# A change to a kernel

A Trainium2 kernel in Tile for eight cores. Each change is traced through the code before it is run; then its result is given, and at the end why.

## The inputs

From the reference program:

~~~python
kernel_name = 'mk_adj_preln_d2_adj_r2_c30c23'
~~~

The reference program's inputs, by name, type and shape, before any split over the cores:

~~~text
x: bfloat16 [8, 1024, 128]
adj: bfloat16 [1024, 1024]
L0_gnn_W: bfloat16 [128, 128]
L0_gnn_b_lin: bfloat16 [128]
L0_gnn_b: bfloat16 [128]
L1_gnn_Wc: bfloat16 [128, 128]
L1_gnn_bc: bfloat16 [128]
L1_gnn_g1: bfloat16 [128]
L1_gnn_be1: bfloat16 [128]
L1_gnn_Wq: bfloat16 [128, 128]
L1_gnn_Wk: bfloat16 [128, 128]
L1_gnn_Wv: bfloat16 [128, 128]
L1_gnn_Wo: bfloat16 [128, 128]
L1_gnn_bo: bfloat16 [128]
L1_gnn_g2: bfloat16 [128]
L1_gnn_be2: bfloat16 [128]
L1_gnn_W1: bfloat16 [128, 256]
L1_gnn_b1: bfloat16 [256]
L1_gnn_W2: bfloat16 [256, 128]
L1_gnn_b2: bfloat16 [128]
L1_gnn_g3: bfloat16 [128]
L1_gnn_be3: bfloat16 [128]
~~~

## The kernel

This version passes the check below.

~~~python
from concourse import bass, mybir
from concourse.masks import make_identity
from concourse.libnrt import ArmIdentity
from concourse.replica_groups import get_dma_mask_from_physical
BF = mybir.dt.bfloat16
F32 = mybir.dt.float32
I32 = mybir.dt.int32
AF = mybir.ActivationFunctionType
ALU = mybir.AluOpType
P = 128
NT = 8
N = 1024
D = 128
H = 4
EPS = 1e-5
L0_SHIFT = 50.0
CHEB_STEPS = 4
RHO = 0.6
WARM = 11
LAG = 4
REP = 32
POOL_MASKS = (8, 13, 18, 23)
CHUNKS = ((0, 4), (4, 2), (6, 2))
def input_shard_spec():
    return {"x": (("core_a", "core_b", "hbm"), None, None)}
def kernel(tc, ins, outs):
    nc = tc.nc
    out = outs[0]
    with (
        tc.tile_pool(name="const", bufs=1) as cp,
        tc.tile_pool(name="work", bufs=2) as wp,
        tc.tile_pool(name="prob", bufs=8) as pp,
        tc.tile_pool(name="small", bufs=4) as sp,
        tc.tile_pool(name="psS", bufs=2, space=bass.MemoryType.PSUM) as psS,
        tc.tile_pool(name="psB", bufs=3, space=bass.MemoryType.PSUM) as psB,
        tc.tile_pool(name="psE", bufs=1, space=bass.MemoryType.PSUM) as psE,
    ):
        def S_ps(dt=F32):
            return psS.tile([P, 1024], dt, name="ps_s", tag="s")
        def S_1(shape, dt=F32):
            return S_ps(dt)[:, 0 : shape[1]]
        def B_ps(shape=(P, 512), dt=F32):
            return psB.tile(list(shape), dt, name="ps_b", tag="b")
        def E_ps(shape=(P, 512), dt=F32):
            return psE.tile(list(shape), dt, name="ps_e", tag="e")
        def const(name, shape, dt=BF):
            return cp.tile(list(shape), dt, name=name)
        x_sb = const("x_sb", [P, NT, D])
        for c, (t0, nb) in enumerate(CHUNKS):
            eng = nc.scalar if c == 0 else nc.sync
            eng.dma_start(out=x_sb[:, t0 : t0 + nb], in_=ins["x"][0, t0 * P : (t0 + nb) * P].rearrange("(p t) d -> p t d", t=nb))
        nc.scalar.preload_act_table_set("natural_log_exp_and_others")
        ident = const("ident", [P, P])
        make_identity(nc, ident[:])
        ones = const("ones", [P, P])
        nc.vector.memset(ones[:], 1.0)
        wide = const("wide", [P, 512])
        nc.vector.memset(wide[:], 0.0)
        ps = E_ps()
        for _ in range(WARM):
            nc.tensor.matmul(ps[:], lhsT=ones[:], rhs=wide[:], start=True, stop=True)
        def keep_warm(ps, n):
            for _ in range(n):
                nc.tensor.matmul(ps[:, 0:512], lhsT=ones[:], rhs=wide[:], start=True, stop=True)
        W0 = const("W0", [P, D])
        nc.sync.dma_start(out=W0[:], in_=ins["L0_gnn_W"][:, :])
        def col(name, key):
            n = ins[key].shape[0] // P
            raw = const(name + "_raw", [P, n])
            nc.sync.dma_start(out=raw[:], in_=ins[key][:].rearrange("(t p) -> p t", p=P))
            t = const(name, [P, n], F32)
            nc.gpsimd.tensor_copy(out=t[:], in_=raw[:])
            return t
        def row(name, key):
            t = const(name, [P, D])
            nc.sync.dma_start(out=t[:], in_=ins[key][:].partition_broadcast(P))
            return t
        A = const("A", [P, NT, N])
        for t in range(NT):
            nc.sync.dma_start(out=A[:, t], in_=ins["adj"][t * P : (t + 1) * P, :])
            if t == 0:
                blin_c = col("blin_c", "L0_gnn_b_lin")
        blin_r = row("blin_r", "L0_gnn_b_lin")
        b_r = row("b_r", "L0_gnn_b")
        wts = {}
        for k in ("Wc", "Wq", "Wk", "Wv", "Wo"):
            wts[k] = const(k, [P, D])
            nc.sync.dma_start(out=wts[k][:], in_=ins["L1_gnn_" + k][:, :])
        bc_r = row("bc_r", "L1_gnn_bc")
        g1c = col("g1c", "L1_gnn_g1")
        be1c = col("be1c", "L1_gnn_be1")
        bo_c = col("bo_c", "L1_gnn_bo")
        g2c = col("g2c", "L1_gnn_g2")
        be2c = col("be2c", "L1_gnn_be2")
        W1 = const("W1", [P, 256])
        nc.sync.dma_start(out=W1[:], in_=ins["L1_gnn_W1"][:, :])
        W2 = const("W2", [P, 2, D])
        nc.sync.dma_start(out=W2[:], in_=ins["L1_gnn_W2"][:, :].rearrange("(t p) d -> p t d", p=P))
        b1c = col("b1c", "L1_gnn_b1")
        b2_r = row("b2_r", "L1_gnn_b2")
        g3_r = row("g3_r", "L1_gnn_g3")
        be3_r = row("be3_r", "L1_gnn_be3")
        onesf = const("onesf", [P, P], F32)
        nc.vector.memset(onesf[:], 1.0)
        mhalf = const("mhalf", [P, NT], F32)
        nc.vector.memset(mhalf[:], -0.5)
        sh_t = const("sh_t", [P, 1], F32)
        nc.vector.memset(sh_t[:], -L0_SHIFT)
        eps_t = const("eps_t", [P, 1], F32)
        nc.vector.memset(eps_t[:], EPS)
        def rsqrt_newton(r, var, nt):
            def t(name, dt=F32):
                return sp.tile([P, nt], dt, name=name, tag=f"{name}{nt}")
            ve = t("ve")
            nc.vector.tensor_scalar(out=ve[:], in0=var, scalar1=EPS, scalar2=None, op0=ALU.add)
            half = t("half", I32)
            nc.vector.tensor_scalar(out=half[:], in0=ve[:].bitcast(I32), scalar1=1, scalar2=None, op0=ALU.arith_shift_right)
            guess = t("guess", I32)
            nc.vector.tensor_scalar(out=guess[:], in0=half[:], scalar1=-1.0, scalar2=float(0x5F3759DF), op0=ALU.mult, op1=ALU.add)
            cur = guess[:].bitcast(F32)
            for k in range(3):
                sq = t("sq")
                nc.vector.tensor_tensor(out=sq[:], in0=cur, in1=cur, op=ALU.mult)
                w = t("w")
                nc.vector.scalar_tensor_tensor(out=w[:], in0=sq[:], scalar=-0.5, in1=ve[:], op0=ALU.mult, op1=ALU.mult)
                nxt = r if k == 2 else t("nxt")
                nc.vector.scalar_tensor_tensor(out=nxt[:], in0=w[:], scalar=1.5, in1=cur, op0=ALU.add, op1=ALU.mult)
                cur = nxt[:]
        def ln(dst, src, nt, rstd="act", sides=None):
            st = sp.tile([P, nt, 6], F32, name="st", tag=f"st{nt}")
            mv = sp.tile([P, nt, 2], F32, name="mv", tag=f"mv{nt}")
            for t in range(nt):
                nc.vector.bn_stats(out=st[:, t], in_=src(t))
            for t in range(nt):
                nc.vector.bn_aggr(out=mv[:, t], in_=st[:, t])
            r = sp.tile([P, nt], F32, name="r", tag=f"r{nt}")
            if rstd == "act":
                lv = sp.tile([P, nt], F32, name="lv", tag=f"lv{nt}")
                nc.scalar.activation(out=lv[:], in_=mv[:, :, 1], func=AF.Ln, bias=eps_t[:])
                nc.scalar.activation(out=r[:], in_=lv[:], func=AF.Exp, scale=-0.5)
            elif rstd == "newton":
                rsqrt_newton(r, mv[:, :, 1], nt)
            else:
                ve = sp.tile([P, nt], F32, name="ve", tag=f"ve{nt}")
                nc.vector.tensor_scalar(out=ve[:], in0=mv[:, :, 1], scalar1=EPS, scalar2=None, op0=ALU.add)
                nc.gpsimd.tensor_tensor(out=r[:], in0=ve[:], in1=mhalf[:, 0:nt], op=ALU.pow)
            sides = sides or (nc.vector,) * nt
            if nc.scalar in sides:
                nmr = sp.tile([P, nt], F32, name="nmr", tag=f"nmr{nt}")
                nc.vector.scalar_tensor_tensor(out=nmr[:], in0=mv[:, :, 0], scalar=-1.0, in1=r[:], op0=ALU.mult, op1=ALU.mult)
            for t in range(nt):
                if sides[t] is nc.scalar:
                    nc.scalar.activation(out=dst(t), in_=src(t), func=AF.Identity, scale=r[:, t : t + 1], bias=nmr[:, t : t + 1])
                else:
                    sides[t].tensor_scalar(out=dst(t), in0=src(t), scalar1=mv[:, t, 0:1], scalar2=r[:, t : t + 1],
                                           op0=ALU.subtract, op1=ALU.mult)
        def transposes(src, nt):
            ps = S_ps(BF)
            for t in range(nt):
                nc.tensor.transpose(ps[:, t * P : (t + 1) * P], src(t), ident[:])
            return ps[:, 0 : nt * P]
        def relu_to_cols(dst, ps, t0, nb, eng):
            o = dst[:, t0 * P : (t0 + nb) * P].rearrange("d (p t) -> d t p", t=nb)
            i = ps.rearrange("d (t p) -> d t p", t=nb)
            if eng is nc.scalar:
                nc.scalar.activation(out=o, in_=i, func=AF.Relu)
            else:
                nc.vector.tensor_scalar(out=o, in0=i, scalar1=0.0, scalar2=None, op0=ALU.max)
        sched = tc.manual_schedule(engines={mybir.EngineType.PE})
        sched.__enter__()
        xz = const("xz", [P, NT, D])
        xrT = const("xrT", [P, N])
        hT = [const(f"hT{k}", [P, 512]) for k in range(2)]
        V0 = const("V0", [P, NT, 129])
        nc.gpsimd.memset(V0[:, :, 128:129], 1.0)
        AT = const("AT", [P, NT, N])
        S = const("S", [P, NT, N])
        e = const("e", [P, NT])
        E = const("E", [P, NT, P])
        En = const("En", [P, NT, P])
        cs = const("cs", [P, 2], F32)
        mu4 = const("four_mu", [P, 1], F32)
        xb = const("xb", [P, NT, D], F32)
        y = const("y", [P, NT, D], F32)
        def transpose_A(t):
            ps = B_ps((P, N), BF)
            for j in range(NT):
                nc.tensor.transpose(ps[:, j * P : (j + 1) * P], A[:, t, j * P : (j + 1) * P], ident[:])
            src = ps[:].rearrange("p (j i) -> p j i", j=NT)
            dst = AT[:, :, t * P : (t + 1) * P]
            if t in (1, 4):
                nc.scalar.activation(out=dst, in_=src, func=AF.Copy)
            else:
                nc.vector.tensor_copy(out=dst, in_=src)
        def column_sums(t):
            for j in range(NT):
                nc.tensor.matmul(dps[:, 1, j], lhsT=A[:, t, j * P : (j + 1) * P], rhs=ones[:, 0:REP],
                                 start=(t == 0 and j == 0), stop=(t == NT - 1), skip_group_check=True)
        def row_sums(t):
            for j in range(NT):
                nc.tensor.matmul(dps[:, 0, t], lhsT=AT[:, j, t * P : (t + 1) * P], rhs=ones[:, 0:REP],
                                 start=False, stop=(j == NT - 1), skip_group_check=True)
        pes = []
        def l0_scores(m):
            ps = S_ps()
            for hf in range(2):
                nc.tensor.matmul(ps[:, hf * 512 : hf * 512 + 512], lhsT=hT[m // 4][:, (m % 4) * P : (m % 4 + 1) * P],
                                 rhs=hT[hf][:], start=True, stop=True)
            pe = pp.tile([P, N], BF, name="pe", tag="pe")
            nc.scalar.activation(out=pe[:], in_=ps[:], func=AF.Exp, bias=sh_t[:])
            pes.append(pe)
        def colsum(V, w):
            ps = B_ps((P, w))
            for t in range(NT):
                nc.tensor.matmul(ps[:], lhsT=ones[:], rhs=V(t), start=(t == 0), stop=(t == NT - 1))
            return ps
        for t0 in (0, 4):
            ln(lambda t: xz[:, t0 + t], lambda t: x_sb[:, t0 + t], 4,
               sides=(nc.vector, nc.vector, nc.gpsimd, nc.scalar) if t0 == 0 else (nc.vector, nc.gpsimd, nc.vector, nc.scalar))
        dps = E_ps((P, 2, NT, REP))
        def take_A(t):
            transpose_A(t)
            column_sums(t)
        take_A(0)
        take_A(1)
        for k, (t0, nb) in enumerate(CHUNKS):
            relu_to_cols(xrT, transposes(lambda t: xz[:, t0 + t], nb), t0, nb, nc.scalar if k == 1 else nc.vector)
            if k == 0:
                take_A(2)
        take_A(3)
        ps = S_ps()
        for hf in range(2):
            nc.tensor.matmul(ps[:, hf * 512 : hf * 512 + 512], lhsT=W0[:], rhs=xrT[:, hf * 512 : hf * 512 + 512], start=True, stop=True)
        nc.scalar.activation(out=hT[0][:], in_=ps[:, 0:512], func=AF.Identity, bias=blin_c[:])
        nc.vector.tensor_scalar(out=hT[1][:], in0=ps[:, 512:], scalar1=blin_c[:], scalar2=None, op0=ALU.add)
        take_A(4)
        take_A(5)
        l0_scores(0)
        take_A(6)
        l0_scores(1)
        take_A(7)
        l0_scores(2)
        for hf in range(2):
            ps = B_ps()
            for t in range(4):
                nc.tensor.matmul(ps[:, t * P : (t + 1) * P], lhsT=xrT[:, (hf * 4 + t) * P : (hf * 4 + t + 1) * P], rhs=W0[:], start=True, stop=True)
            src = ps[:].rearrange("p (t d) -> p t d", t=4)
            if hf == 0:
                nc.vector.tensor_copy(out=V0[:, 0:4, 0:128], in_=src)
            else:
                nc.scalar.activation(out=V0[:, 4:8, 0:128], in_=src, func=AF.Copy)
        l0_scores(3)
        for t in range(NT):
            row_sums(t)
        vs0 = const("vs0", [P, 129])
        ps = colsum(lambda t: V0[:, t], 129)
        nc.scalar.activation(out=vs0[:], in_=ps[:], func=AF.Copy)
        bb = const("bb", [P, D], F32)
        nc.gpsimd.tensor_tensor(out=bb[:], in0=blin_r[:], in1=b_r[:], op=ALU.add)
        nc.gpsimd.tensor_tensor(out=xb[:], in0=x_sb[:], in1=bb[:].unsqueeze(1).broadcast_to([P, NT, D]), op=ALU.add)
        def matvec(v, M):
            ps = E_ps((P, NT, REP))
            for j in range(NT):
                for i in range(NT):
                    nc.tensor.matmul(ps[:, i], lhsT=M[:, j, i * P : (i + 1) * P], rhs=v[:, j : j + 1].broadcast_to([P, REP]),
                                     start=(j == 0 and i == 0), stop=(j == NT - 1), skip_group_check=True)
                if j == 3:
                    yield
            return ps[:, :, 0]
        def eig():
            with tc.high_priority():
                dsb = sp.tile([P, 2, NT], F32, name="dsb", tag="dsb")
                nc.vector.tensor_copy(out=dsb[:], in_=dps[:, :, :, 0])
                ub = sp.tile([P, NT], BF, name="ub", tag="ub")
                nc.vector.tensor_tensor(out=ub[:], in0=dsb[:, 0], in1=dsb[:, 1], op=ALU.add)
                nc.vector.tensor_scalar(out=e[:], in0=dsb[:, 0], scalar1=0.0, scalar2=None, op0=ALU.is_equal)
            yield
            with tc.high_priority():
                tot = E_ps((P, NT))
                nc.tensor.matmul(tot[:], lhsT=ones[:], rhs=ub[:], start=True, stop=True)
                tr = sp.tile([P, 1], F32, name="tr", tag="tr")
                nc.vector.tensor_reduce(out=tr[:], in_=tot[:], axis=mybir.AxisListType.X, op=ALU.add)
                nc.vector.tensor_scalar(out=tr[:], in0=tr[:], scalar1=RHO / N, scalar2=1e-6, op0=ALU.mult, op1=ALU.max)
                nc.vector.reciprocal(out=cs[:, 0:1], in_=tr[:])
                nc.vector.tensor_scalar(out=cs[:, 1:2], in0=cs[:, 0:1], scalar1=2.0, scalar2=None, op0=ALU.mult)
                v_prev = ones[:, 0:NT]
                v_cur = sp.tile([P, NT], BF, name="vk", tag="vk")
                nc.vector.tensor_scalar(out=v_cur[:], in0=ub[:], scalar1=cs[:, 0:1], scalar2=None, op0=ALU.mult)
            yield
            for k in range(CHEB_STEPS):
                with tc.high_priority():
                    u = yield from matvec(v_cur, S)
                    if k < CHEB_STEPS - 1:
                        v_new = sp.tile([P, NT], BF, name="vk", tag="vk")
                        nc.vector.scalar_tensor_tensor(out=v_new[:], in0=u, scalar=cs[:, 1:2], in1=v_prev, op0=ALU.mult, op1=ALU.subtract)
                        v_prev, v_cur = v_cur[:], v_new
                yield
            with tc.high_priority():
                pr = sp.tile([P, 3, NT], F32, name="pr", tag="pr")
                us = sp.tile([P, NT], F32, name="us", tag="us")
                nc.vector.tensor_copy(out=us[:], in_=u)
                nc.vector.tensor_tensor(out=pr[:, 0], in0=v_cur[:], in1=v_cur[:], op=ALU.mult)
                nc.vector.tensor_tensor(out=pr[:, 1], in0=us[:], in1=v_cur[:], op=ALU.mult)
                nc.vector.tensor_tensor(out=pr[:, 2], in0=us[:], in1=us[:], op=ALU.mult)
                dots = E_ps((P, 3 * NT))
                nc.tensor.matmul(dots[:], lhsT=onesf[:], rhs=pr[:].rearrange("p a b -> p (a b)"), start=True, stop=True)
                dd = const("dd", [P, 3], F32)
                nc.vector.tensor_reduce(out=dd[:], in_=dots[:].rearrange("p (a b) -> p a b", a=3), axis=mybir.AxisListType.X, op=ALU.add)
                mu = const("mu", [P, 2], F32)
                nc.vector.reciprocal(out=mu[:, 0:1], in_=dd[:, 0:1])
                nc.vector.tensor_scalar(out=mu[:, 0:1], in0=mu[:, 0:1], scalar1=dd[:, 1:2], scalar2=2e-8, op0=ALU.mult, op1=ALU.add)
                nc.vector.reciprocal(out=mu[:, 1:2], in_=mu[:, 0:1])
                nc.vector.tensor_scalar(out=mu4[:], in0=mu[:, 1:2], scalar1=4.0, scalar2=None, op0=ALU.mult)
        eg = eig()
        step = lambda: next(eg, None)
        step()
        l0_scores(4)
        step()
        l0_scores(5)
        def nat(t):
            t0, nb = next((a, b) for a, b in CHUNKS if a <= t < a + b)
            return bass.ds(t0 * P + t - t0, P, step=nb)
        av = [B_ps((P, 3 * 129)) for _ in range(3)]
        def av_slice(i):
            return av[i // 3][:, (i % 3) * 129 : (i % 3) * 129 + 129]
        def l0_mask(m):
            pm = pp.tile([P, N], BF, name="pm", tag="pm", bufs=4)
            nc.vector.tensor_tensor(out=pm[:], in0=pes[m][:], in1=AT[:, m], op=ALU.mult)
            return pm
        def l0_av(m, pm):
            for i in range(NT):
                nc.tensor.matmul(av_slice(i), lhsT=pm[:, nat(i)], rhs=V0[:, m],
                                 start=(m == 0 and i % 3 == 0), stop=False, skip_group_check=True)
        def add_S(t, eng):
            eng.tensor_tensor(out=S[:, t], in0=A[:, t], in1=AT[:, t], op=ALU.add)
        add_S(6, nc.gpsimd)
        add_S(7, nc.gpsimd)
        nc.gpsimd.tensor_tensor(out=E[:], in0=ident[:].unsqueeze(1).broadcast_to([P, NT, P]),
                                in1=e[:].unsqueeze(2).broadcast_to([P, NT, P]), op=ALU.mult)
        for t0, nb in CHUNKS:
            nc.gpsimd.tensor_copy(out=En[:, t0 : t0 + nb].rearrange("q t p -> q (t p)").rearrange("q (t p) -> q t p", t=nb),
                                  in_=E[:, t0 : t0 + nb].rearrange("q t p -> q (t p)").rearrange("q (p t) -> q t p", t=nb))
        add_S(0, nc.vector)
        add_S(1, nc.vector)
        pms = [l0_mask(0)]
        add_S(2, nc.vector)
        add_S(3, nc.vector)
        pms.append(l0_mask(1))
        add_S(4, nc.vector)
        add_S(5, nc.vector)
        l0_scores(6)
        l0_scores(7)
        for m in range(NT):
            l0_av(m, pms[m])
            if m + 2 < NT:
                pms.append(l0_mask(m + 2))
            if m in (3, 4):
                step()
        for i in range(NT):
            nc.tensor.matmul(av_slice(i), lhsT=En[:, i], rhs=vs0[:], start=False, stop=True, skip_group_check=True)
        step()
        rs = const("rs", [P, NT], F32)
        yz = const("yz", [P, NT, D])
        hxT = const("hxT", [P, N])
        G = const("G", [P, NT, D])
        Gb = const("Gb", [P, NT, D])
        for k in range(3):
            n = min(3, NT - 3 * k)
            nc.vector.reciprocal(out=rs[:, 3 * k : 3 * k + n],
                                 in_=av[k][:, 0 : n * 129].rearrange("p (t d) -> p t d", d=129)[:, :, 128])
        def y_ln(t0):
            for i in range(t0, t0 + 4):
                nc.vector.scalar_tensor_tensor(out=y[:, i], in0=av_slice(i)[:, 0:128], scalar=rs[:, i : i + 1], in1=xb[:, i],
                                               op0=ALU.mult, op1=ALU.add)
            ln(lambda t: yz[:, t0 + t], lambda t: y[:, t0 + t], 4, sides=(nc.scalar, nc.vector, nc.vector, nc.scalar))
        def y_cols(c):
            t0, nb = CHUNKS[c]
            if c == 0:
                ps = transposes(lambda t: yz[:, t0 + t], nb)
            else:
                ps = B_ps((P, nb * P), BF)
                for t in range(nb):
                    nc.tensor.transpose(ps[:, t * P : (t + 1) * P], yz[:, t0 + t], ident[:])
                ps = ps[:]
            relu_to_cols(hxT, ps, t0, nb, nc.scalar if c != 2 else nc.vector)
        def g_half(hf):
            h4 = slice(hf * 4, hf * 4 + 4)
            ps = S_ps()
            for t in range(4):
                nc.tensor.matmul(ps[:, t * P : (t + 1) * P], lhsT=hxT[:, (hf * 4 + t) * P : (hf * 4 + t + 1) * P], rhs=wts["Wc"][:], start=True, stop=True)
            src = ps[:, 0:512].rearrange("p (t d) -> p t d", t=4)
            if hf == 0:
                nc.scalar.activation(out=G[:, h4], in_=src, func=AF.Copy)
            else:
                nc.vector.tensor_copy(out=G[:, h4], in_=src)
            nc.gpsimd.tensor_tensor(out=Gb[:, h4], in0=G[:, h4], in1=bc_r[:].unsqueeze(1).broadcast_to([P, 4, D]), op=ALU.subtract)
        y_ln(0)
        step()
        step()
        step()
        y_ln(4)
        y_cols(0)
        step()
        g_half(0)
        warm = S_ps()
        keep_warm(warm, 4)
        y_cols(1)
        y_cols(2)
        step()
        keep_warm(warm, 2)
        g_half(1)
        keep_warm(warm, 2)
        for _ in eg:
            pass
        x1T = [const(f"x1T{k}", [P, 512]) for k in range(2)]
        x1b = [const(f"x1b{k}", [P, 512]) for k in range(2)]
        qT = [const(f"qT{k}", [P, 512]) for k in range(2)]
        kT = [const(f"kT{k}", [P, 512]) for k in range(2)]
        V = [const(f"V{k}", [P, 4, H, 33]) for k in range(2)]
        for k in range(2):
            nc.gpsimd.memset(V[k][:, :, :, 32:33], 1.0)
        vsum = const("vsum", [P, H * 33])
        vs_ps = []
        def x1_pre(hf):
            U = B_ps()
            for i in range(4):
                for t in range(NT):
                    nc.tensor.matmul(U[:, i * P : (i + 1) * P], lhsT=AT[:, t, (hf * 4 + i) * P : (hf * 4 + i + 1) * P], rhs=G[:, t],
                                     start=(t == 0), stop=(t == NT - 1))
            h = wp.tile([P, 4, D], F32, name="h", tag="h")
            nc.vector.scalar_tensor_tensor(out=h[:].rearrange("p t d -> p (t d)"), in0=U[:], scalar=mu4[:],
                                           in1=Gb[:, hf * 4 : hf * 4 + 4].rearrange("p t d -> p (t d)"), op0=ALU.mult, op1=ALU.subtract)
            z = wp.tile([P, 4, D], BF, name="z", tag="z")
            ln(lambda t: z[:, t], lambda t: h[:, t], 4, sides=(nc.vector, nc.scalar, nc.vector, nc.scalar) if hf == 0 else (nc.vector, nc.vector, nc.vector, nc.gpsimd))
            return z
        def x1_t(hf, z):
            sl = slice(hf * 512, hf * 512 + 512)
            zt = E_ps((P, 512), BF)
            for t in range(4):
                nc.tensor.transpose(zt[:, t * P : (t + 1) * P], z[:, t], ident[:])
            hr = wp.tile([P, 512], BF, name="hr", tag="hr")
            nc.scalar.activation(out=hr[:], in_=zt[:], func=AF.Relu, scale=g1c[:], bias=be1c[:])
            nc.vector.tensor_tensor(out=x1T[hf][:], in0=hr[:], in1=hxT[:, sl], op=ALU.add)
            nc.gpsimd.tensor_scalar(out=x1b[hf][:], in0=x1T[hf][:], scalar1=bo_c[:], scalar2=None, op0=ALU.add)
        def x1_qk(hf):
            ps = B_ps()
            nc.tensor.matmul(ps[:], lhsT=wts["Wk"][:], rhs=x1T[hf][:], start=True, stop=True)
            nc.scalar.activation(out=kT[hf][:], in_=ps[:], func=AF.Copy)
            ps = E_ps()
            nc.tensor.matmul(ps[:], lhsT=wts["Wq"][:], rhs=x1T[hf][:], start=True, stop=True)
            nc.vector.tensor_copy(out=qT[hf][:], in_=ps[:])
        def x1_v(hf):
            ps = B_ps()
            for t in range(4):
                nc.tensor.matmul(ps[:, t * P : (t + 1) * P], lhsT=x1T[hf][:, t * P : (t + 1) * P], rhs=wts["Wv"][:], start=True, stop=True)
            nc.vector.tensor_copy(out=V[hf][:, :, :, 0:32], in_=ps[:].rearrange("p (t h d) -> p t h d", t=4, h=H))
        scale = 1.0 / (32.0 ** 0.5)
        yb = const("yb", [P, NT, D], F32)
        every = [const(f"every{c}", [P, 8, nb * D]) for c, (_, nb) in enumerate(CHUNKS)]
        fin = [const(f"fin{c}", [P, nb * D]) for c, (_, nb) in enumerate(CHUNKS)]
        accs = {}
        groups = [(c, m0, g) for c, (t0, nb) in enumerate(CHUNKS) for m0 in range(0, NT, 4 // nb) for g in range(2)]
        def cols(tiles, t0, nb):
            return tiles[t0 // 4][:, (t0 % 4) * P : (t0 % 4 + nb) * P]
        def scores(i):
            c, m0, g = groups[i]
            t0, nb = CHUNKS[c]
            w, mg = nb * P, 4 // nb
            ps = S_ps()
            for k in range(mg):
                m = m0 + k
                for h in (2 * g, 2 * g + 1):
                    o = (h % 2) * 512 + k * w
                    nc.tensor.matmul(ps[:, o : o + w], lhsT=kT[m // 4][32 * h : 32 * h + 32, (m % 4) * P : (m % 4 + 1) * P],
                                     rhs=cols(qT, t0, nb)[32 * h : 32 * h + 32], start=True, stop=True)
            pe = pp.tile([P, 1024], BF, name="pe", tag="pe")
            nc.scalar.activation(out=pe[:], in_=ps[:], func=AF.Exp, scale=scale)
            pm = pp.tile([P, 2, mg, w], BF, name="pm1", tag="pm1", bufs=7)
            eng = nc.gpsimd if i in POOL_MASKS else nc.vector
            with tc.high_priority():
                eng.tensor_tensor(out=pm[:], in0=pe[:].rearrange("p (h k n) -> p h k n", h=2, k=mg),
                                  in1=AT[:, m0 : m0 + mg, t0 * P : t0 * P + w].unsqueeze(1).broadcast_to([P, 2, mg, w]), op=ALU.mult)
            return pm
        def weigh(i, pm):
            c, m0, g = groups[i]
            t0, nb = CHUNKS[c]
            mg = 4 // nb
            if m0 == 0 and g == 0:
                accs[c] = [B_ps((P, 2, H, 33)) for _ in range(nb // 2)]
            acc = accs[c]
            for k in range(mg):
                for h in (2 * g, 2 * g + 1):
                    for b in range(nb):
                        nc.tensor.matmul(acc[b // 2][:, b % 2, h], lhsT=pm[:, h % 2, k, b * P : (b + 1) * P], rhs=V[(m0 + k) // 4][:, (m0 + k) % 4, h],
                                         start=(m0 + k + g + h == 0 and b % 2 == 0), stop=False, skip_group_check=True)
            if m0 + mg == NT and g == 1:
                for b in range(nb):
                    nc.tensor.matmul(acc[b // 2][:, b % 2].rearrange("p h d -> p (h d)"), lhsT=E[:, t0 + b], rhs=vsum[:],
                                     start=False, stop=True, skip_group_check=True)
        x2T = [const(f"x2T{c}", [P, nb * P]) for c, (_, nb) in enumerate(CHUNKS)]
        def ffn_in(c):
            t0, nb = CHUNKS[c]
            w = nb * P
            acc = accs[c]
            on = wp.tile([P, nb, H, 32], BF, name="on", tag=f"on{nb}")
            for k, a in enumerate(acc):
                rec = sp.tile([P, 2, H], F32, name="rec", tag="rec")
                nc.vector.reciprocal(out=rec[:], in_=a[:, :, :, 32])
                nc.vector.tensor_tensor(out=on[:, 2 * k : 2 * k + 2], in0=a[:, :, :, 0:32],
                                        in1=rec[:].unsqueeze(3).broadcast_to([P, 2, H, 32]), op=ALU.mult)
            yield 1 if c == 1 else 2
            alloc = B_ps if c == 2 else E_ps
            ot = alloc((P, w), BF)
            for t in range(nb):
                nc.tensor.transpose(ot[:, t * P : (t + 1) * P], on[:, t].rearrange("p h d -> p (h d)"), ident[:])
            onT = wp.tile([P, w], BF, name="onT", tag=f"onT{nb}")
            nc.vector.tensor_copy(out=onT[:], in_=ot[:])
            yield 1 if c == 1 else 2
            ps = alloc((P, w))
            for t in range(nb):
                nc.tensor.matmul(ps[:, t * P : (t + 1) * P], lhsT=cols(x1b, t0 + t, 1), rhs=ident[:], start=(t == 0), stop=False,
                                 skip_group_check=True)
            for t in range(nb):
                nc.tensor.matmul(ps[:, t * P : (t + 1) * P], lhsT=onT[:, t * P : (t + 1) * P], rhs=wts["Wo"][:], start=False, stop=True,
                                 skip_group_check=True)
            z = wp.tile([P, nb, D], BF, name="z2", tag=f"z2{nb}")
            if c < 2:
                ln(lambda t: z[:, t], lambda t: ps[:, t * P : (t + 1) * P], nb, "act" if c == 0 else "pool")
            else:
                st = sp.tile([P, nb, 6], F32, name="st", tag=f"st{nb}")
                mv = sp.tile([P, nb, 2], F32, name="mv", tag=f"mv{nb}")
                for t in range(nb):
                    nc.vector.bn_stats(out=st[:, t], in_=ps[:, t * P : (t + 1) * P])
                for t in range(nb):
                    nc.vector.bn_aggr(out=mv[:, t], in_=st[:, t])
                ve = sp.tile([P, nb], F32, name="ve", tag=f"ve{nb}")
                nc.vector.tensor_scalar(out=ve[:], in0=mv[:, :, 1], scalar1=EPS, scalar2=None, op0=ALU.add)
                r = sp.tile([P, nb], F32, name="r", tag=f"r{nb}")
                nc.gpsimd.tensor_tensor(out=r[:], in0=ve[:], in1=mhalf[:, 0:nb], op=ALU.pow)
                yield 1
                for t in range(nb):
                    nc.vector.tensor_scalar(out=z[:, t], in0=ps[:, t * P : (t + 1) * P], scalar1=mv[:, t, 0:1], scalar2=r[:, t : t + 1],
                                            op0=ALU.subtract, op1=ALU.mult)
            yield 3 if c == 1 else 4
            zt = alloc((P, w), BF)
            for t in range(nb):
                nc.tensor.transpose(zt[:, t * P : (t + 1) * P], z[:, t], ident[:])
            nc.vector.tensor_scalar(out=x2T[c][:], in0=zt[:], scalar1=g2c[:], scalar2=be2c[:], op0=ALU.mult, op1=ALU.add)
        gls = [const(f"gl{c}", [P, 2, nb * P]) for c, (_, nb) in enumerate(CHUNKS)]
        up = {}
        down = {}
        st3, r3, nm3, z3s = {}, {}, {}, {}
        def up_mm(c):
            w = CHUNKS[c][1] * P
            up[c] = ps = S_ps()
            for j in range(2):
                nc.tensor.matmul(ps[:, j * 512 : j * 512 + w], lhsT=W1[:, j * P : (j + 1) * P], rhs=x2T[c][:], start=True, stop=True)
        def gelu(c):
            w = CHUNKS[c][1] * P
            for j in range(2):
                nc.scalar.activation(out=gls[c][:, j], in_=up[c][:, j * 512 : j * 512 + w], func=AF.Gelu, bias=b1c[:, j : j + 1])
        def down_pre(c, alloc):
            nb = CHUNKS[c][1]
            down[c] = ps = alloc((P, nb * P))
            nc.tensor.matmul(ps[:], lhsT=ident[:], rhs=b2_r[:].unsqueeze(1).broadcast_to([P, nb, D]), start=True, stop=False)
            for t in range(nb):
                nc.tensor.matmul(ps[:, t * P : (t + 1) * P], lhsT=x2T[c][:, bass.ds(t, P, step=nb)], rhs=ident[:], start=False, stop=False)
        def down_mm(c):
            nb = CHUNKS[c][1]
            for j in range(2):
                for t in range(nb):
                    nc.tensor.matmul(down[c][:, t * P : (t + 1) * P], lhsT=gls[c][:, j, bass.ds(t, P, step=nb)], rhs=W2[:, j],
                                     start=False, stop=(t == nb - 1 and j == 1))
        def ln3_stats(c):
            nb = CHUNKS[c][1]
            st = sp.tile([P, nb, 6], F32, name="st", tag=f"st{nb}")
            mv = sp.tile([P, nb, 2], F32, name="mv", tag=f"mv3{c}", bufs=1)
            for t in range(nb):
                nc.vector.bn_stats(out=st[:, t], in_=down[c][:, t * P : (t + 1) * P])
            for t in range(nb):
                nc.vector.bn_aggr(out=mv[:, t], in_=st[:, t])
            st3[c] = mv
        def ln3_rstd(c):
            nb = CHUNKS[c][1]
            r3[c] = r = sp.tile([P, nb], F32, name="r", tag=f"r3{c}", bufs=1)
            if c == 2:
                rsqrt_newton(r, st3[c][:, :, 1], nb)
            else:
                ve = sp.tile([P, nb], F32, name="ve", tag=f"ve{nb}")
                nc.vector.tensor_scalar(out=ve[:], in0=st3[c][:, :, 1], scalar1=EPS, scalar2=None, op0=ALU.add)
                nc.gpsimd.tensor_tensor(out=r[:], in0=ve[:], in1=mhalf[:, 0:nb], op=ALU.pow)
        def ln3_shift(c):
            nb = CHUNKS[c][1]
            nm3[c] = sp.tile([P, nb], F32, name="nmr", tag=f"nmr3{c}", bufs=1)
            nc.vector.scalar_tensor_tensor(out=nm3[c][:], in0=st3[c][:, :, 0], scalar=-1.0, in1=r3[c][:], op0=ALU.mult, op1=ALU.mult)
        def ln3_apply(c):
            nb = CHUNKS[c][1]
            z3s[c] = z3 = wp.tile([P, nb, D], BF, name="z3", tag=f"z3{c}", bufs=1)
            for t in range(nb):
                src = down[c][:, t * P : (t + 1) * P]
                if c == 2:
                    nc.vector.tensor_scalar(out=z3[:, t], in0=src, scalar1=st3[c][:, t, 0:1], scalar2=r3[c][:, t : t + 1],
                                            op0=ALU.subtract, op1=ALU.mult)
                else:
                    nc.scalar.activation(out=z3[:, t], in_=src, func=AF.Identity, scale=r3[c][:, t : t + 1], bias=nm3[c][:, t : t + 1])
        def finish(c):
            t0, nb = CHUNKS[c]
            zg = wp.tile([P, nb, D], BF, name="zg", tag=f"zg{nb}")
            nc.vector.tensor_tensor(out=zg[:], in0=z3s[c][:], in1=g3_r[:].unsqueeze(1).broadcast_to([P, nb, D]), op=ALU.mult)
            nc.vector.tensor_tensor(out=fin[c][:].rearrange("p (t d) -> p t d", t=nb), in0=zg[:], in1=yb[:, t0 : t0 + nb], op=ALU.add)
        z0 = x1_pre(0)
        z1 = x1_pre(1)
        x1_t(0, z0)
        x1_qk(0)
        pms = {}
        queue = []
        wait = 0
        def advance():
            nonlocal wait
            wait -= 1
            if queue and wait <= 0:
                try:
                    wait = next(queue[0])
                except StopIteration:
                    queue.pop(0)
                    wait = 1
        nc.gpsimd.tensor_tensor(out=yb[:], in0=y[:], in1=be3_r[:].unsqueeze(1).broadcast_to([P, NT, D]), op=ALU.add)
        n = len(groups)
        for i in range(n + LAG):
            if i < n:
                if i == 2:
                    x1_t(1, z1)
                    x1_v(0)
                if i == 5:
                    x1_qk(1)
                if i == 6:
                    x1_v(1)
                if i == 8:
                    ps = E_ps((P, H * 33))
                    for t in range(NT):
                        nc.tensor.matmul(ps[:], lhsT=ones[:], rhs=V[t // 4][:, t % 4].rearrange("p h d -> p (h d)"), start=(t == 0), stop=(t == NT - 1))
                    nc.vector.tensor_copy(out=vsum[:], in_=ps[:])
                pms[i] = scores(i)
            if i >= LAG:
                k = i - LAG
                weigh(k, pms.pop(k))
                c, m0, g = groups[k]
                if k + 1 == n or groups[k + 1][0] != c:
                    if c < 2:
                        queue.append(ffn_in(c))
            advance()
        while queue:
            advance()
        last = ffn_in(2)
        sched.__exit__(None, None, None)
        sched = tc.manual_schedule(engines={mybir.EngineType.PE, mybir.EngineType.Activation, mybir.EngineType.DVE, mybir.EngineType.Pool})
        sched.__enter__()
        up_mm(0)
        gelu(0)
        next(last)
        down_pre(0, E_ps)
        next(last)
        up_mm(1)
        gelu(1)
        next(last)
        down_mm(0)
        down_pre(1, S_1)
        down_mm(1)
        ln3_stats(0)
        ln3_rstd(0)
        next(last)
        for _ in last:
            pass
        up_mm(2)
        gelu(2)
        ln3_stats(1)
        ln3_rstd(1)
        ln3_shift(0)
        ln3_apply(0)
        down_pre(2, B_ps)
        down_mm(2)
        ln3_shift(1)
        ln3_apply(1)
        ln3_stats(2)
        finish(0)
        ln3_rstd(2)
        finish(1)
        ln3_apply(2)
        finish(2)
        sched.__exit__(None, None, None)
        phys = {ArmIdentity(k, n=128).logical: k for k in range(128)}
        with tc.collective(replica_groups=[list(range(8))], shared_outs=[t[:] for t in every], sems=3) as cc:
            for arm in tc.SwitchCoreId([mybir.EngineType.Pool, mybir.EngineType.SP], n=128):
                rank = arm.logical % 8
                dst = ArmIdentity(phys[arm.logical - rank], n=128)
                peers = [phys[arm.logical - rank + k] for k in range(8)]
                landed = sum(get_dma_mask_from_physical(k, dst.pa.phys).bit_count() for k in peers)
                for c, (t0, nb) in enumerate(CHUNKS):
                    cc.remote_dma(every[c][:, rank], fin[c][:], remote_sem=cc.sems[c], pid=dst.pa.pnc, routing_id=dst.pa.rid,
                                  dma_engine_mask=get_dma_mask_from_physical(arm.pa.phys, dst.pa.phys))
                if rank == 0:
                    for c, (t0, nb) in enumerate(CHUNKS):
                        cc.wait_inc(cc.sems[c], landed, acquire=[every[c][:]])
                        nc.sync.dma_start(out=out[:, t0 * P : (t0 + nb) * P].rearrange("r (p t) d -> p r (t d)", t=nb),
                                          in_=every[c][:])
~~~

## The check

Each version is built for the chip and then run in the instruction-level simulator with its race detector on. The run must end, and the outputs must be finite and agree with the reference within bounds. A version can fail by a data race, a semaphore race, a deadlock, NaN or inf, wrong values, a read of memory that it has not written, or a refusal by the build. The simulator fills memory that was never written with NaN and refuses most reads of bytes that still belong to an earlier tile. Tile gives a tile its slot at its first write; tiles of one tag take their slots in the order in which the code first writes them, while other ready work may be reordered; a deadlock over slots is found when the kernel is built.

## Change 1, to the kernel above

~~~diff
--- before.py
+++ after.py
@@ -19,7 +19,7 @@
 WARM = 11
 LAG = 4
 REP = 32
-POOL_MASKS = (8, 13, 18, 23)
+POOL_MASKS = (16, 18, 21, 23, 26)
 CHUNKS = ((0, 4), (4, 2), (6, 2))
 def input_shard_spec():
     return {"x": (("core_a", "core_b", "hbm"), None, None)}
@@ -508,14 +508,14 @@
                 nc.vector.reciprocal(out=rec[:], in_=a[:, :, :, 32])
                 nc.vector.tensor_tensor(out=on[:, 2 * k : 2 * k + 2], in0=a[:, :, :, 0:32],
                                         in1=rec[:].unsqueeze(3).broadcast_to([P, 2, H, 32]), op=ALU.mult)
-            yield 1 if c == 1 else 2
-            alloc = B_ps if c == 2 else E_ps
+            yield 2
+            alloc = B_ps if c else E_ps
             ot = alloc((P, w), BF)
             for t in range(nb):
                 nc.tensor.transpose(ot[:, t * P : (t + 1) * P], on[:, t].rearrange("p h d -> p (h d)"), ident[:])
             onT = wp.tile([P, w], BF, name="onT", tag=f"onT{nb}")
             nc.vector.tensor_copy(out=onT[:], in_=ot[:])
-            yield 1 if c == 1 else 2
+            yield 2
             ps = alloc((P, w))
             for t in range(nb):
                 nc.tensor.matmul(ps[:, t * P : (t + 1) * P], lhsT=cols(x1b, t0 + t, 1), rhs=ident[:], start=(t == 0), stop=False,
@@ -541,8 +541,8 @@
                 for t in range(nb):
                     nc.vector.tensor_scalar(out=z[:, t], in0=ps[:, t * P : (t + 1) * P], scalar1=mv[:, t, 0:1], scalar2=r[:, t : t + 1],
                                             op0=ALU.subtract, op1=ALU.mult)
-            yield 3 if c == 1 else 4
-            zt = alloc((P, w), BF)
+            yield 6 if c == 0 else 99
+            zt = E_ps((P, w), BF)
             for t in range(nb):
                 nc.tensor.transpose(zt[:, t * P : (t + 1) * P], z[:, t], ident[:])
             nc.vector.tensor_scalar(out=x2T[c][:], in0=zt[:], scalar1=g2c[:], scalar2=be2c[:], op0=ALU.mult, op1=ALU.add)
@@ -614,16 +614,13 @@
         x1_qk(0)
         pms = {}
         queue = []
-        wait = 0
         def advance():
-            nonlocal wait
-            wait -= 1
-            if queue and wait <= 0:
-                try:
-                    wait = next(queue[0])
-                except StopIteration:
-                    queue.pop(0)
-                    wait = 1
+            for item in list(queue):
+                item[1] -= 1
+                if item[1] <= 0:
+                    item[1] = next(item[0], None)
+                    if item[1] is None:
+                        queue.remove(item)
         nc.gpsimd.tensor_tensor(out=yb[:], in0=y[:], in1=be3_r[:].unsqueeze(1).broadcast_to([P, NT, D]), op=ALU.add)
         n = len(groups)
         for i in range(n + LAG):
@@ -647,45 +644,45 @@
                 c, m0, g = groups[k]
                 if k + 1 == n or groups[k + 1][0] != c:
                     if c < 2:
-                        queue.append(ffn_in(c))
+                        queue.append([ffn_in(c), 1])
             advance()
-        while queue:
-            advance()
+        (tail1, _), = queue
         last = ffn_in(2)
         sched.__exit__(None, None, None)
         sched = tc.manual_schedule(engines={mybir.EngineType.PE, mybir.EngineType.Activation, mybir.EngineType.DVE, mybir.EngineType.Pool})
         sched.__enter__()
+        next(last)
         up_mm(0)
         gelu(0)
+        for _ in tail1:
+            pass
         next(last)
         down_pre(0, E_ps)
-        next(last)
         up_mm(1)
-        gelu(1)
         next(last)
         down_mm(0)
-        down_pre(1, S_1)
-        down_mm(1)
+        gelu(1)
         ln3_stats(0)
         ln3_rstd(0)
-        next(last)
         for _ in last:
             pass
+        down_pre(1, S_1)
         up_mm(2)
+        down_mm(1)
         gelu(2)
+        ln3_shift(0)
+        ln3_apply(0)
         ln3_stats(1)
         ln3_rstd(1)
-        ln3_shift(0)
-        ln3_apply(0)
         down_pre(2, B_ps)
         down_mm(2)
         ln3_shift(1)
         ln3_apply(1)
+        finish(0)
         ln3_stats(2)
-        finish(0)
         ln3_rstd(2)
+        ln3_apply(2)
         finish(1)
-        ln3_apply(2)
         finish(2)
         sched.__exit__(None, None, None)
         phys = {ArmIdentity(k, n=128).logical: k for k in range(128)}
@@ -694,12 +691,15 @@
                 rank = arm.logical % 8
                 dst = ArmIdentity(phys[arm.logical - rank], n=128)
                 peers = [phys[arm.logical - rank + k] for k in range(8)]
-                landed = sum(get_dma_mask_from_physical(k, dst.pa.phys).bit_count() for k in peers)
+                landed = sum(get_dma_mask_from_physical(k, dst.pa.phys).bit_count() for k in peers[1:])
                 for c, (t0, nb) in enumerate(CHUNKS):
+                    if rank == 0:
+                        nc.sync.dma_start(out=out[0, t0 * P : (t0 + nb) * P].rearrange("(p t) d -> p (t d)", t=nb), in_=fin[c][:])
+                        continue
                     cc.remote_dma(every[c][:, rank], fin[c][:], remote_sem=cc.sems[c], pid=dst.pa.pnc, routing_id=dst.pa.rid,
                                   dma_engine_mask=get_dma_mask_from_physical(arm.pa.phys, dst.pa.phys))
                 if rank == 0:
                     for c, (t0, nb) in enumerate(CHUNKS):
                         cc.wait_inc(cc.sems[c], landed, acquire=[every[c][:]])
-                        nc.sync.dma_start(out=out[:, t0 * P : (t0 + nb) * P].rearrange("r (p t) d -> p r (t d)", t=nb),
-                                          in_=every[c][:])
+                        nc.sync.dma_start(out=out[1:8, t0 * P : (t0 + nb) * P].rearrange("r (p t) d -> p r (t d)", t=nb),
+                                          in_=every[c][:, 1:8])
~~~

### Trace

**Step 1. The hunks, in order.**
- `POOL_MASKS` becomes (16, 18, 21, 23, 26): which `pm1` multiplies run on Pool.
- `ffn_in`: the first two yields become 2, and `alloc` becomes `B_ps if c else E_ps`, so chunk 1's `ot` and `ps` move from tag "e" to tag "b".
- `ffn_in`: the third yield becomes 6 or 99, and `zt` is always `E_ps`. Chunk 2's `zt` moves from "b" to "e".
- `advance()` steps every queued generator with its own counter.
- The drain loop becomes `(tail1, _), = queue`, and the append pushes a list.
- The tail is reordered across tags s, b and e and across ACT, DVE and Pool.
- Output: rank 0 stores its own `fin` straight to `out[0]`, `landed` counts `peers[1:]`, and the last store reads `every[c][:, 1:8]`.

**Step 2. Pool masks.** `groups` has 16 entries for chunk 0 (0..15), 8 for chunk 1 (16..23) and 8 for chunk 2 (24..31), so all five indices exist. The operands are `pe`, `AT` and `pm`, all in SBUF, so Pool may touch them. `pm1` has 7 buffers. `scores(i)` runs before `weigh(i-4)`, so five are live at most. This closes.

**Step 3. The queue by hand.**
- At i=19, k=15 ends chunk 0. `ffn_in(0)` is pushed with 1 and its first stage runs at once, yielding 2.
- At i=21 `ot` is written in "e". At i=23 `ps` is written in "e", and 6 is yielded.
- The counter then falls 5, 4, 3, 2, 1, 0 over i=24..29, so `zt` in "e" and `x2T[0]` are written at i=29 and the item is removed.
- At i=27, k=23 ends chunk 1. `ffn_in(1)` is pushed and its first stage reads `accs[1]`. At i=29 `ot` is written in "b", and at i=31 `ps` in "b" with the whole `ln` of chunk 1; 99 is yielded.
- The loop ends at i=35 with the counter at 95.

Does `(tail1, _), = queue` unpack? The queue holds exactly one two-element list, so it does. Removal while iterating goes over `list(queue)`, a copy.

**Step 4. Tag "b", three slots.** First writes run `accs[0]` (two tiles, i=4), `accs[1]` (i=20), `accs[2]` (i=28), `ot1` (i=29), `ps1` (i=31). `accs[0]` is last read by the first stage of `ffn_in(0)` at i=19, so `accs[2]` and `ot1` find slots there. `accs[1]` is last read at i=27, so `ps1` finds one. `ps1` is last read by the `ln` inside the same stage, before the 99. The tail adds `ot2`, `ps2` and `down[2]`. By then `accs[2]` is read by the first `next(last)`, `ot1` by its `onT` copy, and `ps1` by its `ln`. Each predecessor's last reader stands earlier in the code, so no cycle lies in "b".

**Step 5. Tag "s", two slots, in the tail.** The order is `up[0]`, `up[1]`, `down[1]` (through `S_1`), `up[2]`. `down[1]` needs `gelu(0)`, which stands earlier. `up[2]` needs `gelu(1)`, also earlier than `up_mm(2)`. `down[1]` stays live until `ln3_apply(1)`, but no further "s" tile follows. This closes.

**Step 6. Stages of `last`, counted.** Chunk 2 has four yields: after `on`, after `onT`, after the Pool `pow` (`yield 1`), and the 99.
- The first `next(last)`, before `up_mm(0)`, runs `on`.
- The second, after `tail1`, writes `ot2` and `onT`.
- The third, after `up_mm(1)`, writes `ps2`, its stats and `r`.
- `for _ in last` then runs the `z` tensor_scalars, passes the 99, writes `zt` and computes `x2T[2]`.

**Step 7. Tag "e", one slot, in the tail.** The pool is `tc.tile_pool(name="psE", bufs=1, ...)`. First writes in code order are `zt1` (inside `for _ in tail1`), then `down[0]` from `down_pre(0, E_ps)`, then `zt2` from `zt = E_ps((P, w), BF)` inside `for _ in last`.

`zt1` is last read by the `x2T[1]` tensor_scalar, which precedes `down_pre(0, E_ps)`, so `down[0]` gets the slot. When is `down[0]` released? Its readers are `ln3_stats(0)`, which stands before `for _ in last`, and `ln3_apply(0)`, whose `src = down[c][:, t * P : (t + 1) * P]` feeds a ScalarE activation. `ln3_apply(0)` stands after `for _ in last`, after `up_mm(2)` and after `gelu(2)`.

So `zt2`'s first transpose waits for `ln3_apply(0)`. Can `ln3_apply(0)` run ahead of it?

**Step 8. Following that question.** `ln3_apply(0)` takes `bias=nm3[c]`, which `ln3_shift(0)` writes on `nc.vector`. The second manual schedule lists PE, Activation, DVE and Pool, so those engines keep the written order.
- On DVE, `nc.vector.tensor_scalar(out=x2T[c][:], in0=zt[:], ...)` for c=2 stands before `ln3_shift(0)`. It reads `zt2`, so it waits for the transposes.
- On ACT, `gelu(2)` stands before `ln3_apply(0)`. It reads `up[2]`, which `up_mm(2)` makes from `x2T[2]`, which again needs `zt2`.

The cycle is: the `zt2` transposes wait for the "e" slot; the slot waits for `ln3_apply(0)`; that waits for `ln3_shift(0)` on DVE and `gelu(2)` on ACT; both wait for `zt2`. Two separate arms close it.

Could `zt2` go elsewhere? All eight banks are spoken for: "s" takes 2 × 4 KiB (four banks), "b" three and "e" one. The Trainium skill's PSUM page gives 8 banks of 2 KiB per partition. The tile's tag is fixed in any case. In the earlier version `alloc` for c=2 was `B_ps`, so `zt2` did not queue behind `down[0]`.

**Step 9. The remaining tail.** `down_pre(0, E_ps)` needs `x2T[0]`, written at i=29. `up_mm(1)` needs `x2T[1]`, written by `tail1` just before. `ln3_shift(0)` precedes `ln3_apply(0)`, and `finish(0)` and `finish(1)` follow their applies. No name is used before it is written.

**Step 10. Output.** On rank 0 the `continue` skips the remote copy, so `every[c][:, 0]` is never written; the store reads only `[:, 1:8]`. `landed` sums seven senders, matching the seven ranks that send. The local store covers `out[0]` and the other `out[1:8]`, which are disjoint. `fin[c]` as `[P, nb*D]` agrees with `(p t) d -> p (t d)`. How `wait_inc` treats the unwritten column in `acquire` is not printed, but only ordering is asked of it. No fault shows here.

**Step 11. Weighing.** The one fault found is the slot cycle on tag "e" between `down[0]` and `zt2`. It rests on written order alone, holds for every run, and would be met while the kernel is built, before any data moves. The forecast is a deadlock over the single psE slot.

Verdict before the run: it deadlocks (chance of passing: 3 in 100).

### Result

The version deadlocked.

~~~text
concourse.bass_interp.DeadlockException: Deadlock detected!
Tile ps_e_1916 (needed by I-1917, InstMatmult from kernel.py::547) is waiting for a slot of tag 'e' of pool 'psE' (bufs=1); all of that tag's slots are held by ps_e_1865.
If the tiles on a line above must be live at the same time, raise bufs= for their tag or give some of them another tag.
Core 0, ins I-1918, InstMatmult from kernel.py::547 deadlocked waiting for instruction I-1917, InstMatmult from kernel.py::547 to start in instruction I-1918
Core 0, ins I-1919, InstTensorScalarPtr from kernel.py::548 deadlocked waiting for instruction I-1918, InstMatmult from kernel.py::547 to complete in instruction I-1919
Core 0, ins I-1919, InstTensorScalarPtr from kernel.py::548 deadlocked waiting for instruction I-1917, InstMatmult from kernel.py::547 to complete in instruction I-1919
Core 0, ins I-1921, InstMatmult from kernel.py::565 deadlocked waiting for instruction I-1918, InstMatmult from kernel.py::547 to start in instruction I-1921
Core 0, ins I-1922, InstMatmult from kernel.py::567 deadlocked waiting for instruction I-1921, InstMatmult from kernel.py::565 to start in instruction I-1922
Core 0, ins I-1923, InstMatmult from kernel.py::567 deadlocked waiting for instruction I-1922, InstMatmult from kernel.py::567 to start in instruction I-1923
Core 0, ins I-1923, InstMatmult from kernel.py::567 deadlocked waiting for instruction I-1921, InstMatmult from kernel.py::565 to start in instruction I-1923
Core 0, ins I-1925, InstMatmult from kernel.py::557 deadlocked waiting for instruction I-1919, InstTensorScalarPtr from kernel.py::548 to complete in instruction I-1925
Core 0, ins I-1925, InstMatmult from kernel.py::557 deadlocked waiting for instruction I-1921, InstMatmult from kernel.py::565 to start in instruction I-1925
Core 0, ins I-1925, InstMatmult from kernel.py::557 deadlocked waiting for instruction I-1923, 
~~~

## Trying a fix

Steps 7 and 8 found this: ps_e_1916 is chunk 2's zt at line 547, ps_e_1865 is down[0], and the lone psE slot cannot free first. The repair must decouple them; returning only chunk 2's zt to tag "b" leaves the reordered tail intact.

~~~diff
--- before.py
+++ after.py
@@ -543,5 +543,5 @@
                                             op0=ALU.subtract, op1=ALU.mult)
             yield 6 if c == 0 else 99
-            zt = E_ps((P, w), BF)
+            zt = (B_ps if c == 2 else E_ps)((P, w), BF)
             for t in range(nb):
                 nc.tensor.transpose(zt[:, t * P : (t + 1) * P], z[:, t], ident[:])
~~~

Tag "b" now ends with ot2, ps2, zt2 and down[2] over three slots. When zt2 is first written only ps2 may still be live, and down[2] can follow ot2, whose reader, the onT copy, stands earlier. Tag "e" keeps zt1 then down[0], with no later tile. No PSUM is added. The remaining risk is a fault hidden in the rank 0 output path, where column 0 of every stays unwritten; it looks sound. Chance of passing: 89 in 100.

The patched version was refused by the build.

~~~text
ValueError: After the barrier signal I-2007 (kernel.py:689), a core can reach the end of the program without waiting for the barrier (by arm 4 of any switch_core_id). On that path, issue one of the tc.collective's transfers or signals, or call its wait_entry_barrier.
~~~

### A second try, on top of the first

The first fault is gone: the slot deadlock no longer appears, and another fault that it hid shows. After barrier signal I-2007 (line 689, likely the tc.collective line) a core can end, by arm 4, without waiting for the barrier. Every other rank issues three cc.remote_dma calls, which wait for it. On rank 0 the change's continue skips all three, and cc.wait_inc by default executes nothing, so arm 4 is likely a rank 0 arm. The path needs one transfer, signal or wait_entry_barrier; that call requires a keyword, synchronizes, whose meaning is not printed. A transfer needs no guess: rank 0 sends chunk 0 to itself as before the change, and sems[0] must then count eight senders, while sems[1] and sems[2] keep seven. All direct stores to out[0] stay.

~~~diff
--- before.py
+++ after.py
@@ -692,14 +692,15 @@
                 dst = ArmIdentity(phys[arm.logical - rank], n=128)
                 peers = [phys[arm.logical - rank + k] for k in range(8)]
-                landed = sum(get_dma_mask_from_physical(k, dst.pa.phys).bit_count() for k in peers[1:])
+                landed = [sum(get_dma_mask_from_physical(k, dst.pa.phys).bit_count() for k in peers[int(c > 0) :]) for c in range(len(CHUNKS))]
                 for c, (t0, nb) in enumerate(CHUNKS):
                     if rank == 0:
                         nc.sync.dma_start(out=out[0, t0 * P : (t0 + nb) * P].rearrange("(p t) d -> p (t d)", t=nb), in_=fin[c][:])
-                        continue
+                        if c > 0:
+                            continue
                     cc.remote_dma(every[c][:, rank], fin[c][:], remote_sem=cc.sems[c], pid=dst.pa.pnc, routing_id=dst.pa.rid,
                                   dma_engine_mask=get_dma_mask_from_physical(arm.pa.phys, dst.pa.phys))
                 if rank == 0:
                     for c, (t0, nb) in enumerate(CHUNKS):
-                        cc.wait_inc(cc.sems[c], landed, acquire=[every[c][:]])
+                        cc.wait_inc(cc.sems[c], landed[c], acquire=[every[c][:]])
                         nc.sync.dma_start(out=out[1:8, t0 * P : (t0 + nb) * P].rearrange("r (p t) d -> p r (t d)", t=nb),
                                           in_=every[c][:, 1:8])
~~~

Rank 0 now issues one transfer, so every arm passes the barrier. sems[0] gains the masks of all eight senders, its own included, which is the sum the passing kernel waited for; the other two gain seven. The self-transfer writes only column 0 of every[0], which no store reads, and shares fin[0] with the direct store as a reader. A miscount or a race on the semaphores is the remaining risk, but each piece was used in the passing version. Chance of passing: 90 in 100.

The patched version passed the check.

The run confirms that the slot deadlock and the missing barrier wait are both cured; the patched version was not run on a chip. Rank 0's chunk 0 send stays, unread, so that part of the change is given up. "each piece was used in the passing version" is false: direct stores and seven-sender counts were new. No printed line shows that the barrier call "requires a keyword, synchronizes".

## Why change 1 failed

A tile needs a slot at its first write, says the check's text, and with one buffer that waits for the last reader of the tag's earlier tile; written order under `manual_schedule` can put that reader behind the new tile. The passing kernel has the same late `ln3_apply(0)`, protected by `alloc = B_ps if c == 2 else E_ps` and `zt = alloc((P, w), BF)`. Change 1's `zt = E_ps((P, w), BF)` took that protection away.

The second rule comes from the build's own message: after a collective's barrier signal, each path to the end of the program must wait for the barrier, through a transfer, a signal or `wait_entry_barrier`. Before the change rank 0 sent its three chunks to itself, and those sends supplied the wait.

On a chip. The build stops while the instructions are being ordered, so no program exists and nothing reaches a chip.

The trace in hindsight. The forecast was right. Steps 7 and 8 decided it. The message confirms the waiting tile and that the only slot was held, and shows `up_mm(2)` blocked behind it; it is cut off before it reaches `ln3_apply(0)`, so that part of the cycle rests on the written order in the code.

Step 4 is incomplete where it says "First writes run `accs[0]` (two tiles, i=4), `accs[1]` (i=20)": `x1_qk(1)` at i=5 and `x1_v(1)` at i=6 also take "b" tiles in between. They rotate through the third slot and are read at once, so the conclusion holds.

Step 10's "No fault shows here" missed a fault. It saw that `continue` skips the remote copy on rank 0, but not that the copies were all that made rank 0 wait for the entry barrier. The first try's run showed this once the deadlock was gone, so that try's "it looks sound" was wrong as well. The count of seven senders in that step holds; in the patched version `sems[0]` counts eight, because rank 0 sends chunk 0 to itself.

To carry over. When a change moves a tile to another tag, or reorders the tiles of a tag or their uses, list that tag's tiles in order of first write and check that every use of the tile whose slot a later tile takes can run before the later tile's first write. Where `manual_schedule` fixes engine order, follow each such use back through its own engine's earlier instructions. When a change drops one rank's transfers, check that its path still waits for the collective's entry barrier.
